# A change to a kernel

A Trainium2 kernel in raw Bass. Each change is traced through the code before it is run; then its result is given, and at the end why.

## The inputs

The reference program's inputs, by name, type and shape:

~~~text
x: float32 [32, 512, 512]
ctx_1024: float32 [32, 512, 512]
itok_SxS2_0_2016: int32 [512, 512]
L0_xattn_igate_w: float32 [8, 1536]
L0_xattn_igate_b: float32 [8]
L0_xattn_fgate_w: float32 [8, 1536]
L0_xattn_fgate_b: float32 [8]
L0_xattn_rpe: float32 [2017, 512]
L0_xattn_ln_w: float32 [512]
L0_xattn_ln_b: float32 [512]
L0_ffn_base_w: float32 [512, 512]
L0_ffn_base_b: float32 [512]
L0_ffn_gate_w: float32 [10, 512]
L0_ffn_lora_A: float32 [8, 16, 512]
L0_ffn_lora_B: float32 [8, 512, 16]
~~~

## The kernel

This version passes the check below. Parts that the changes do not touch are left out, as marked.

~~~python
from contextlib import ExitStack
import concourse.bass as bass
from concourse import mybir
P = 128
F32 = mybir.dt.float32
I32 = mybir.dt.int32
U32 = mybir.dt.uint32
ALU = mybir.AluOpType
ACT = mybir.ActivationFunctionType
AX_X = mybir.AxisListType.X
BANK = 512
LN_EPS = 1e-5
NORM_EPS = 1e-6
ROUTE_SCALING = 2.0
class Stage:
    BEFORE = 3
    def __init__(self, sem, steps):
        self.sem, self.steps = sem, list(steps)
        self.number = {s: n + 1 for n, s in enumerate(self.steps)}
        self.n = len(self.steps)
        self.taken = 0
    def start(self, engine):
        engine.sem_inc(self.sem, self.BEFORE * self.n)
# ... lines 24 to 29 left out
    def at(self, rnd, name, back=0):
        return self.sem, self.done(rnd, name, back)
    def inc(self, name):
        return self.sem, self.step(name)
class Line:
    def __init__(self, sem, steps):
        self.sem, self.steps = sem, list(steps)
        self.number = {s: n + 1 for n, s in enumerate(self.steps)}
        self.taken = 0
    def inc(self, name):
        assert self.steps[self.taken] == name, (name, self.steps[self.taken])
        self.taken += 1
        return self.sem, 1
    def at(self, name):
        return self.sem, self.number[name]
class TwoRounds:
# ... lines 46 to 49 left out
    def start(self, engine):
        self.early.start(engine)
        self.late.start(engine)
    def at(self, rnd, name, back=0):
        return self.part(name).at(rnd, name, back)
    def inc(self, name):
        return self.part(name).inc(name)
class Round:
    def __init__(self, k, c):
        self.b, self.par, self.half = k * 2 + c, c % 2, k + c // 2
def build(nc, x, ctxt, hops, igate_w, igate_b, fgate_w, fgate_b, rpe, ln_w, ln_b,
          base_w, base_b, gate_w, lora_A, lora_B, out):
    B, S, DIM = x.shape
    NH = igate_w.shape[0]
    DH = DIM // NH
    KT = DIM // P
    ST = S // P
    E_ALL = gate_w.shape[0]
    E, RANK = lora_A.shape[0], lora_A.shape[1]
    ER = E * RANK
    HPT = P // DH
    assert HPT == 2 and ER == P and B * HPT * 2 == P and ST == 4 and KT == 4
    VG = P // B
    SEG_GROUPS = P // VG
    GROUPS = S // VG
# ... lines 75 to 80 stand in the diff
    Q_OFF = {3: 0, 0: 512, 2: 640, 1: 1024}
    CAUSAL = P * ST * (ST + 1) // 2
    BLOCKS = [[(0, 0), (0, 1), (0, 2), (0, 3)], [(1, 1), (1, 2), (1, 3), (3, 3)], [(2, 2), (2, 3)]]
    RUNS = [[(0, 0, 4 * P)], [(1, 0, 3 * P), (3, 3 * P, P)], [(2, 0, 2 * P)]]
    WIDTH = [4 * P, 4 * P, 2 * P]
    UNITS = len(BLOCKS) * (NH // HPT)
    DECAYS = 4
    DOUBLES = UNITS // 2
    VC = DH - 1
    def Z_SECOND(z):
        return z[:, ER + E_ALL:ER + E_ALL + E]
    with ExitStack() as ctx:
        def sem(name):
            return ctx.enter_context(nc.semaphore(name))
        psum = ctx.enter_context(nc.psum_tensor("psum", [P, 8 * BANK], F32))
        ARENA = 51900
        arena = ctx.enter_context(nc.sbuf_tensor("arena", [P, ARENA], F32))
        top = [0]
        def place(n):
            top[0] += n
            assert top[0] <= ARENA, top[0]
            return arena[:, top[0] - n:top[0]]
        def bank(n, width=BANK):
            return psum[:, n * BANK:n * BANK + width]
        ident = place(P)
        base_wT = place(KT * DIM).rearrange("p (k o) -> p k o", k=KT)
        route_wT = place(KT * (ER + E_ALL)).rearrange("p (k o) -> p k o", k=KT)
        lora_bT = place(DIM)
        gate_qT = place(KT * GR).rearrange("p (k g) -> p k g", k=KT)
        gate_cT = place(KT * GR).rearrange("p (k g) -> p k g", k=KT)
        ln_w1 = place(DIM)
        ln_b_all = place(DIM)
        base_b_all = place(DIM)
        one = place(1)
        eps_col = place(1)
        experts = place(E_ALL)
        g_b = place(1)
        after_constants = top[0]
        hopsT = place(ST * S).rearrange("p (t v) -> p t v", t=ST)
        x_group = [place(DIM) for _ in range(X_BUFS)]
        x_norm = place(DIM)
        x_stats = place(8)
        q_turned = [place(KT * VG * B) for _ in range(2)]
# ... lines 124 to 134 stand in the diff
        lora_a_raw = place(DIM)
        gate_raw = place(DIM)
        lora_b_raw = place(KT * ER).rearrange("p (t e r) -> p t e r", t=KT, e=E)
        mgate_raw = place(3 * DIM)
        mgate_sum = place(DIM)
        top[0] = after_constants
        xq = [place(DIM) for _ in range(ST)]
        xq_norm = [place(DIM) for _ in range(2)]
        xq_stats = [place(16) for _ in range(2)]
        context = place(ST * DIM).rearrange("p (t d) -> p t d", t=ST)
        value_mean = [place(NH) for _ in range(2)]
        values = [place(ST * DIM).rearrange("p (t h c) -> p t h c", t=ST, h=NH) for _ in range(2)]
        qT = [place(KT * S).rearrange("p (k s) -> p k s", k=KT) for _ in range(2)]
        kT = [place(KT * S).rearrange("p (k s) -> p k s", k=KT) for _ in range(2)]
        top_pair = [place(HPT * S) for _ in range(2)]
        hop_in = [place(HPT * CAUSAL).rearrange("p (e c) -> p e c", e=HPT) for _ in range(2)]
        decay = [place(HPT * 4 * P).rearrange("p (e c) -> p e c", e=HPT) for _ in range(DECAYS)]
        attT = place(S)
        att = [place(ST * DIM).rearrange("p (t h c) -> p t h c", t=ST, h=NH) for _ in range(2)]
# ... lines 154 to 158 left out
        x_res = [place(DIM) for _ in range(2)]
        att_w = place(DIM).rearrange("p (h d) -> p h d", h=NH)
        x1 = [place(DIM) for _ in range(2)]
        x1_b = [place(DIM) for _ in range(2)]
        ffn_x = place(DIM)
        ffn_xT = [place(DIM).rearrange("p (k s) -> p k s", k=KT) for _ in range(2)]
        mixT = place(P)
        mix = place(P)
        out_tile = [place(DIM) for _ in range(2)]
        g_z, g_m, g_l, g_c, g_zi, g_rows, g_ctx = [place(S) for _ in range(7)]
        statT = [place(ST * GR).rearrange("p (t g) -> p t g", t=ST) for _ in range(2)]
        f_stats = place(16)
        route = place(64)
        hop_dram = [[nc.dram_tensor(f"hop_products_{s}_{c}", (NH * B, DIAG, P * s + DIAG * (c + 1)), F32).ap()
                     for c in range(QUARTERS)] for s in range(ST)]
        top_dram = nc.dram_tensor("gate_rows", (B, NH, S), F32).ap()
        hops_loaded = sem("hops_loaded")
        weights_loaded = sem("weights_loaded")
        gate_rows_zero = sem("gate_rows_zero")
        mgates_loaded = sem("mgates_loaded")
        pool_setup = sem("pool_setup")
        dve_setup = sem("dve_setup")
        pe_setup = sem("pe_setup")
        setup_evac = sem("setup_evac")
        x_group_loaded = [sem(f"x_group_loaded{i}") for i in range(X_BUFS)]
        hop_stored = [sem(f"hop_stored{c}") for c in range(QUARTERS)]
# ... lines 185 to 191 stand in the diff
        keys_zero = sem("unwritten_keys_zero")
        TURN_BANKS = [0, 1, 2]
        QUERY_BANK = 7
        quarters = range(QUARTERS)
        FULL = BODIES - 1
        def partner(k):
            return k if k == FULL else FULL - 1 - k
        GROUP = []
        TWO_TILES = ((3, 0), (2, 1))
        for two in TWO_TILES:
            for first in range(2):
                for k in range(BODIES):
                    GROUP += [(two[(c + first) % 2], c, partner(k) if c % 2 else k) for c in quarters]
        def turn_steps(n, v):
            return [("turn", n, v, t) for t in range(GROUP[n][0])]
        def whole_blocks(n):
            s, c, k = GROUP[n]
# ... lines 209 to 211 left out
        def own_keys(n):
            return VG * (GROUP[n][2] + 1)
        def pack_steps(n):
            return [("pack", n - n % 2)] if GROUP[n][2] != FULL else []
        def packed_groups(n):
            return [(n, 0), (n + 1, VG * own_keys(n))]
        def gathers_diag(n):
            return whole_blocks(n) + (n % 2 == 0 and GROUP[n][2] != FULL)
        def last_of_buffer(n):
            return (pack_steps(n) if n % 2 == 0 else []) or diag_steps(n)
        def hop_order(n):
            order = ([] if n else diag_steps(n)) + ([] if n % 2 else pack_steps(n)) + turn_steps(n, 0) + turn_steps(n, 1)
            for v in range(VG):
                if v == VG - 1 and n + 1 < GROUPS:
                    order += diag_steps(n + 1)
                order.append(("prod", n, v))
                if v + 2 < VG:
                    order += turn_steps(n, v + 2)
            return order
# ... lines 231 to 241 stand in the diff
        def evacuated_by(step, part):
            return step[0] == "prod" or turned_number[step] % 2 == part
        def turn_bank(step):
            return bank(TURN_BANKS[turned_number[step] % len(TURN_BANKS)])
        def bank_before(step):
            i = turned_number[step] - len(TURN_BANKS)
            return [turned_tiles[i]] if i >= 0 else []
        pe_h = Line(sem("pe_h"), hop_line)
        dve_h = Line(sem("dve_h"), [o for o in hop_line if evacuated_by(o, 0)])
        act_h = Line(sem("act_h"), [o for o in hop_line if evacuated_by(o, 1)])
        xq_loaded = [sem(f"xq_loaded{t}") for t in range(ST)]
        ctx_loaded = sem("ctx_loaded")
        top_stored = sem("top_stored")
        top_loaded = [sem(f"top_loaded{i}") for i in range(2)]
        tiles = range(ST)
        pairs = range(NH // HPT)
# ... lines 258 to 282 left out
        act_o = Stage(sem("act_o"), [(n, p) for p in pairs for n in ("turned", "copy", "square")])
        pe_o = Stage(sem("pe_o"), [("back", p) for p in pairs])
        dve_o = Stage(sem("dve_o"), [(n, p) for p in pairs for n in ("sum", "sq_sum")] +
# ... lines 286 to 292 left out
        dve_f_steps, act_f_steps, pe_f_steps = [[[], []] for _ in range(3)]
# ... lines 294 to 320 left out
                pe_f_steps[part].append(("base", d - 3))
            if 2 <= d < DOUBLES:
                pe_f_steps[part].append(("route", d - 2))
        dve_f = TwoRounds(*(Stage(sem(f"dve_f{i}"), dve_f_steps[i]) for i in range(2)))
        act_f = TwoRounds(*(Stage(sem(f"act_f{i}"), act_f_steps[i]) for i in range(2)))
        pe_f = TwoRounds(*(Stage(sem(f"pe_f{i}"), pe_f_steps[i]) for i in range(2)))
        pool_f_steps = []
        for t in tiles:
            pool_f_steps += [("x1_b", t - 1)] if t else []
            pool_f_steps += [(n, t) for n in ("x_b", "scale", "weight")]
        pool_f_steps.append(("x1_b", ST - 1))
        pool_f = Stage(sem("pool_f"), pool_f_steps)
        x_groups = x.rearrange("b (g v) d -> g v b d", v=VG)
        x_tiles = x.rearrange("b (t p) d -> b t p d", p=P)
        out_tiles = out.rearrange("b (t p) d -> (b t) p d", p=P)
        ctx_tiles = ctxt.rearrange("b (t p) d -> b p t d", p=P)
        top_rows = top_dram.rearrange("b h s -> b (h s)")
# ... lines 338 to 344 stand in the diff
                         hopsT[:, t, :].bitcast(I32), 1.0, False))
        for k in range(KT):
            jobs.append(([base_raw[:, t, k * P:(k + 1) * P] for t in range(KT)], P, P, base_wT[:, k, :], 1.0, False))
        jobs.append(([lora_a_raw[:, k * P:(k + 1) * P] for k in range(KT)], P, ER, route_wT[:, :, 0:ER], 1.0, True))
        jobs.append(([gate_raw[0:E_ALL, k * P:(k + 1) * P] for k in range(KT)], E_ALL, E_ALL,
                     route_wT[:, :, ER:ER + E_ALL], 1.0, True))
        jobs.append(([lora_b_raw[:, t, :, :].rearrange("p e r -> p (e r)") for t in range(KT)], P, P,
                     lora_bT, ROUTE_SCALING, False))
        jobs.append(([mgate_raw[0:GR, k * P:(k + 1) * P] for k in range(KT)], GR, GR, gate_qT, 1.0, True))
        K_SCALE = float(DH) ** -0.5
        jobs.append(([mgate_sum[0:GR, k * P:(k + 1) * P] for k in range(KT)], GR, GR, gate_cT, 1.0 / K_SCALE, True))
        N_WEIGHTS = 16 * 9
        block = ctx.enter_context(nc.Block())
        def hops_over(engine):
            for line in (pe_h, dve_h, act_h):
                engine.wait_ge(*line.at(line.steps[-1]))
            for c in range(QUARTERS):
                engine.wait_ge(hop_stored[c], 32 * (GROUPS // QUARTERS + 1))
            engine.wait_ge(dve_q.sem, dve_q.done(GROUPS - 1, "norm"))
            engine.wait_ge(pe_q.sem, pe_q.done(GROUPS - 1, "turn"))
            engine.wait_ge(act_q.sem, act_q.done(GROUPS - 1, "copy"))
# ... lines 366 to 371 left out
        def batch_loop(engine, run):
# ... lines 373 to 382 left out
        def hop_copy(engine, copy, line, o, part):
            n = o[1]
            s, c, k = GROUP[n]
            engine.wait_ge(*pe_h.at(o))
            if o[0] == "diag":
                at = P * s + DIAG * o[2]
                copy(rowsT[c % 2][:, :, :, at:at + DIAG],
                     turn_bank(o).rearrange("p (k v m) -> p v k m", k=KT, v=VG)).then_inc(*line.inc(o))
            elif o[0] == "pack":
                for m, first in packed_groups(n):
                    ms, mc, mk = GROUP[m]
                    at = P * ms + DIAG * mc
                    last = copy(rowsT[mc % 2][:, :, :, at:at + own_keys(m)],
                                turn_bank(o).rearrange("p (k w) -> p k w", k=KT)[
                                    :, :, first:first + VG * own_keys(m)].rearrange("p k (v m) -> p v k m", v=VG))
                last.then_inc(*line.inc(o))
            elif o[0] == "turn":
                copy(rowsT[c % 2][:, o[2], :, o[3] * P:(o[3] + 1) * P],
                     turn_bank(o).rearrange("p (k m) -> p k m", k=KT)).then_inc(*line.inc(o))
# ... lines 402 to 412 stand in the diff
                sp.sem_inc(hop_stored[c], 32)
            for i in range(2):
                sp.sem_inc(out_stored[i], 32)
            sp.dma_start(hops_raw.bitcast(I32).rearrange("p (t m) -> p t m", t=ST),
                         hops.rearrange("(t p) m -> p t m", p=P)).then_inc(hops_loaded, 16)
            sp.dma_start(base_raw, base_o).then_inc(weights_loaded, 16)
            sp.dma_start(lora_a_raw, lora_A.rearrange("e r d -> (e r) d")).then_inc(weights_loaded, 16)
            sp.dma_start(gate_raw[0:E_ALL, :], gate_w[:, :]).then_inc(weights_loaded, 16)
            for t in range(KT):
                sp.dma_start(lora_b_raw[:, t, :, :],
                             lora_B.rearrange("e (t o) r -> t o e r", t=KT)[t]).then_inc(weights_loaded, 16)
            sp.dma_start(ln_w1, ln_w.partition_broadcast(P)).then_inc(weights_loaded, 16)
            sp.dma_start(ln_b_all, ln_b.partition_broadcast(P)).then_inc(weights_loaded, 16)
            sp.wait_ge(gate_rows_zero, 2)
            for dst, src in ((mgate_raw[0:NH, :], igate_w[:, :]), (mgate_raw[FG:GR, :], fgate_w[:, :]),
                             (g_b[0:NH, :], igate_b.rearrange("(h o) -> h o", o=1)),
                             (g_b[FG:GR, :], fgate_b.rearrange("(h o) -> h o", o=1)),
                             (base_b_all, base_b.partition_broadcast(P))):
                sp.dma_start(dst, src).then_inc(mgates_loaded, 16)
            def load_packs(half):
                for n in range(half * GROUPS // 2, (half + 1) * GROUPS // 2, 2):
                    if pack_steps(n):
                        for m, first in packed_groups(n):
                            s, c, k = GROUP[m]
                            row, key, w = P * s + DIAG * c + VG * k, P * s + DIAG * c, own_keys(m)
                            sp.dma_start(pack_lists[first:first + VG * w, n // 2:n // 2 + 1],
                                         hops[row:row + VG, key:key + w].rearrange("v (m o) -> v m o", o=1)).then_inc(
                                packs_loaded[half], 16)
            def load_group(n):
                for v in range(VG):
                    sp.dma_start(x_group[n % X_BUFS][v * B:(v + 1) * B, :], x_groups[rows_of(n), v, :, :]).then_inc(
                        x_group_loaded[n % X_BUFS], 16)
            for n in range(X_BUFS):
                load_group(n)
            for half in range(2):
                load_packs(half)
            sp.wait_ge(setup_evac, len(jobs))
            for n in range(GROUPS):
                s, c, k = GROUP[n]
                width = VG * hop_width(n)
                for m in (0, 1) if n == 0 else (n + 1,):
                    if m + X_BUFS < GROUPS:
# ... lines 455 to 461 stand in the diff
                sp.wait_ge(pool_p.sem, pool_p.done(r.b, ("center", ST - 1), 1))
                sp.dma_start(context, ctx_tiles[r.b, :, :, :]).then_inc(ctx_loaded, 16)
            def load_queries(r):
                sp.wait_ge(dve_p.sem, dve_p.done(r.b, ("norm", ST - 1), 1))
                for t in tiles:
                    sp.dma_start(xq[t], x_tiles[r.b, t, :, :]).then_inc(xq_loaded[t], 16)
            def load_hop(r, p, query_tiles):
                sp.wait_ge(pe_a.sem, pe_a.done(r.b, ("score", (3 * p - 4) % UNITS), 1 if p < 2 else 0))
                for i in query_tiles:
                    for c in quarters:
                        sp.dma_start(hop_in[p % 2][c * DIAG:(c + 1) * DIAG, :,
                                                   Q_OFF[i]:Q_OFF[i] + P * i + DIAG * (c + 1)],
                                     hop_load[i][c][p, r.b, :, :, :]).then_inc(hop_loaded[p % 2], 16)
            def load_top(r, p):
                sp.wait_ge(act_a.sem, act_a.done(r.b, ("exp", (3 * p - 4) % UNITS), 1 if p < 2 else 0))
                if p == 0:
                    sp.wait_ge(top_stored, r.b * 16 + 16)
                two = slice(HPT * S * p, HPT * S * (p + 1))
                sp.dma_start(top_pair[p % 2], top_rows[r.b, two].partition_broadcast(P)).then_inc(top_loaded[p % 2], 16)
            def load_residual(r, t):
                sp.wait_ge(*dve_f.at(r.b, ("x1", (t - 2) % ST), 1 if t < 2 else 0))
                sp.dma_start(x_res[t % 2], x_tiles[r.b, t, :, :]).then_inc(xr_loaded[t % 2], 16)
            def store_out(r, t):
                tile = r.b * ST + t
                sp.wait_ge(*dve_f.at(r.b, ("out", t)))
                sp.dma_start(out_tiles[tile, :, :], out_tile[t % 2]).then_inc(out_stored[t % 2], 16)
            def run(rn, rp, ra, rf, rg):
                if rp and not ra:
                    load_context(rp)
                    load_queries(rp)
                    sp.wait_ge(dve_setup, 10)
                    sp.wait_ge(pool_setup, 4)
# ... lines 494 to 518 left out
                if rp:
# ... lines 520 to 522 left out
                    sp.wait_ge(dve_p.sem, dve_p.done(rp.b, "cmax"))
                    sp.dma_start(top_dram[rp.b, :, :], g_z[0:NH, :]).then_inc(top_stored, 16)
# ... lines 525 to 533 left out
            batch_loop(sp, run)
            for i in range(2):
                sp.wait_ge(out_stored[i], 16 * (2 * B) + 32)
        @block.gpsimd
        def _(pool):
# ... lines 539 to 550 left out
            pool.wait_ge(setup_evac, ST)
            groups = hopsT.bitcast(I32).rearrange("p t (g v) -> p g t v", v=VG)
            for n in range(GROUPS):
                s, c, k = GROUP[n]
                here = groups[:, rows_of(n), 0:s, :] if s else None
                here_diag = diag_lists[:, s, c, k, :]
                if n % (GROUPS // 2) == 0:
                    half = n // (GROUPS // 2)
                    pool.wait_ge(lists_ready, (half + 1) * 2 * QUARTERS * VG)
                    pool.wait_ge(packs_loaded[half], 16 * 2 * sum(
                        1 for m in range(half * GROUPS // 2, (half + 1) * GROUPS // 2, 2) if pack_steps(m)))
                if n >= 2:
                    pool.wait_ge(*pe_h.at(last_of_buffer(n - 2)[-1]))
                for j in range(gathers_diag(n)):
                    own = here_diag[:, j:j + 1] if j < whole_blocks(n) else pack_lists[:, n // 2:n // 2 + 1]
                    nc.gpsimd.indirect_dma_start(
                        out=rows_diag[c % 2][:, j, :], out_offset=None, in_=rpe[:, :],
# ... lines 568 to 580 stand in the diff
                def mask_future(r, u):
                    pool.wait_ge(act_a.sem, act_a.done(r.b, ("exp", u)))
                    d = decay[u % DECAYS]
                    if u % 3 == 1:
                        for at in (0, 3 * P):
                            last = nc.gpsimd.affine_select(out=d[:, :, at:at + P], in_=d[:, :, at:at + P],
                                                           compare_op=ALU.is_ge, fill=0.0, base=0,
                                                           pattern=[[0, HPT], [1, P]], channel_multiplier=-1)
                    else:
                        last = nc.gpsimd.affine_select(out=d[:, :, 0:P], in_=d[:, :, 0:P], compare_op=ALU.is_ge,
                                                       fill=0.0, base=0, pattern=[[0, HPT], [1, P]],
                                                       channel_multiplier=-1)
                    last.then_inc(pool_a.sem, pool_a.step(("mask", u)))
                def with_bias(r, t):
                    pool.wait_ge(*dve_f.at(r.b, ("x1", t)))
                    pool.wait_ge(*dve_f.at(r.b, ("out", (t - 2) % ST), 1 if t < 2 else 0))
                    nc.gpsimd.tensor_tensor(x1_b[t % 2], x1[t % 2], base_b_all, ALU.add).then_inc(
                        *pool_f.inc(("x1_b", t)))
                def scale(r, t):
                    pool.wait_ge(xr_loaded[t % 2], r.b * 32 + 16 * (t // 2 + 1))
                    nc.gpsimd.tensor_tensor(x_res[t % 2], x_res[t % 2], ln_b_all, ALU.add).then_inc(
                        *pool_f.inc(("x_b", t)))
# ... lines 603 to 605 left out
                    nc.gpsimd.tensor_tensor(att_w, att[r.par][:, t, :, :],
                                            head_rs[:, t, :].unsqueeze(2).to_broadcast([P, NH, DH]),
                                            ALU.mult).then_inc(*pool_f.inc(("scale", t)))
                    pool.wait_ge(*pool_f.at(r.b, ("scale", t)))
                    flat = att_w.rearrange("p h d -> p (h d)")
                    nc.gpsimd.tensor_tensor(flat, flat, ln_w1, ALU.mult).then_inc(*pool_f.inc(("weight", t)))
# ... lines 612 to 656 left out
        def _(act):
            def rstd(stage, rnd, ln, power, dst, variance, scale=1.0):
                nc.scalar.activation(dst, variance, ACT.Ln, bias=eps_col, scale=scale).then_inc(*stage.inc(ln))
                act.wait_ge(*stage.at(rnd, ln))
                nc.scalar.activation(dst, dst, ACT.Exp, scale=-0.5).then_inc(*stage.inc(power))
# ... lines 662 to 671 left out
                rstd(act_q, g, "ln", "rstd", x_stats[:, 7:8], x_stats[:, 7:8])
            def turned(par, g):
                act.wait_ge(pe_q.sem, pe_q.done(g, "turn"))
                nc.scalar.copy(q_turned[par], bank(QUERY_BANK)).then_inc(act_q.sem, act_q.step("copy"))
            act.wait_ge(dve_setup, 2)
            queries(0, 0)
            act.wait_ge(keys_zero, 3)
            for n in range(GROUPS):
                more = n + 1 < GROUPS
                if more:
                    stats(n + 1)
                for o in hop_order(n):
                    if o == ("prod", n, VG - 2) and more:
                        if n:
                            act.wait_ge(*pe_h.at(("prod", n - 1, VG - 1)))
                        turned((n + 1) % 2, n + 1)
                    if evacuated_by(o, 1):
# ... lines 689 to 695 stand in the diff
                    act.wait_ge(pe_p.sem, pe_p.done(rp.b, ("c", t)))
                    if t == 0:
                        act.wait_ge(pe_a.sem, pe_a.done(rp.b, ("score", UNITS - 1), 2))
                    nc.scalar.mul(kT[rp.par][:, :, t * P:(t + 1) * P],
                                  bank(C_BANK[t]).rearrange("p (k s) -> p k s", k=KT), K_SCALE).then_inc(
                        act_p.sem, act_p.step(("c", t)))
                def queries(t):
                    act.wait_ge(pe_p.sem, pe_p.done(rp.b, ("x", t)))
                    if t == 0:
                        act.wait_ge(pe_a.sem, pe_a.done(rp.b, ("score", UNITS - 1), 2))
                    nc.scalar.copy(qT[rp.par][:, :, t * P:(t + 1) * P],
                                   bank(X_BANK[t]).rearrange("p (k s) -> p k s", k=KT)).then_inc(
                        act_p.sem, act_p.step(("x", t)))
                def root(r, t):
                    act.wait_ge(dve_p.sem, dve_p.done(r.b, ("mean", t)))
                    st = xq_stats[t % 2]
                    rstd(act_p, r.b, ("ln", t), ("rstd", t), st[:, 7:8], st[:, 7:8])
                def unit_decay(r, u):
# ... lines 714 to 719 left out
                    for e in range(HPT):
                        h = HPT * p + e
                        for j, at, width in RUNS[k]:
                            last = nc.scalar.activation(decay[u % DECAYS][:, e, at:at + width],
                                                        top_pair[p % 2][:, e * S + j * P:e * S + j * P + width],
                                                        ACT.Exp, bias=statT[r.par][:, j, h:h + 1], scale=-1.0)
                    last.then_inc(act_a.sem, act_a.step(("exp", u)))
                def pair_turned(r, p):
                    act.wait_ge(pe_a.sem, pe_a.done(r.b, ("value", 3 * p + 2)))
                    act.wait_ge(pe_o.sem, pe_o.done(r.b, ("back", (p - 1) % 4), 1 if p < 1 else 0))
                    nc.scalar.copy(attT, bank(pair_bank(p))).then_inc(act_o.sem, act_o.step(("turned", p)))
                def pair_out(r, p):
                    got = bank(pair_bank(p)).rearrange("p (t e c) -> p t e c", t=ST, e=HPT)
# ... lines 733 to 736 left out
                    nc.scalar.copy(att[r.par][:, :, HPT * p:HPT * (p + 1), :], got).then_inc(
                        act_o.sem, act_o.step(("copy", p)))
# ... lines 739 to 747 left out
                def ffn_norm(r, t):
                    act.wait_ge(*dve_f.at(r.b, ("mean", t)))
                    nc.scalar.mul(f_stats[:, 8:9], f_stats[:, 6:7], -1.0).then_inc(*act_f.inc(("minus", t)))
                    rstd(act_f, r.b, ("ln", t), ("rstd", t), f_stats[:, 7:8], f_stats[:, 7:8])
                    act.wait_ge(*act_f.at(r.b, ("rstd", t)))
                    nc.scalar.mul(f_stats[:, 8:9], f_stats[:, 8:9], f_stats[:, 7:8]).then_inc(
                        *act_f.inc(("shift", t)))
                    act.wait_ge(*act_f.at(r.b, ("shift", t)))
                    act.wait_ge(*pe_f.at(r.b, ("turn", (t - 1) % ST), 1 if t < 1 else 0))
                    nc.scalar.activation(ffn_x, x1[t % 2], ACT.Identity, bias=f_stats[:, 8:9],
                                         scale=f_stats[:, 7:8]).then_inc(*act_f.inc(("norm", t)))
                def second_weight(r, t):
                    act.wait_ge(*dve_f.at(r.b, ("top", t)))
                    nc.scalar.activation(route[:, 2:3], route[:, 8:9], ACT.Exp, bias=route[:, 9:10],
                                         scale=-1.0).then_inc(*act_f.inc(("exp", t)))
                def mix_turned(r, t):
                    act.wait_ge(*pe_f.at(r.b, ("mix", t)))
                    act.wait_ge(*pe_f.at(r.b, ("base", (t - 1) % ST), 1 if t < 1 else 0))
                    nc.scalar.copy(mixT, bank(7)[:, MIX_AT:MIX_AT + P]).then_inc(*act_f.inc(("mixT", t)))
                def ffn_turned(r, t):
                    act.wait_ge(*pe_f.at(r.b, ("turn", t)))
                    act.wait_ge(*pe_f.at(r.b, ("base", (t - 2) % ST), 1 if t < 2 else 0))
                    nc.scalar.copy(ffn_xT[t % 2].rearrange("p k s -> p (k s)"), bank(7)).then_inc(
                        *act_f.inc(("xT", t)))
                def gate_context():
                    act.wait_ge(pe_p.sem, pe_p.done(rp.b, "gates"))
                    act.wait_ge(dve_p.sem, dve_p.done(rp.b, "a", 1))
                    nc.scalar.copy(g_ctx[0:GR, :], bank(6)[2 * FG:2 * FG + GR, :]).then_inc(
# ... lines 776 to 788 left out
                def gate_columns():
# ... lines 790 to 792 left out
                    nc.scalar.copy(statT[rp.par],
                                   bank(6).rearrange("p (t s) -> p t s", t=ST)[:, :, 0:GR]).then_inc(
# ... lines 795 to 896 left out
        def _(dve):
# ... lines 898 to 905 left out
            nc.vector.tensor_copy(hops_f, hops_raw.bitcast(I32).rearrange("p (t m) -> p t m", t=ST)).then_inc(
                dve_setup, 1)
            def evacuate(which):
                for n in which:
                    srcs, rows_in, cols, dst, scale, split = jobs[n]
                    dve.wait_ge(pe_setup, n + 1)
                    src = bank(n % 8, len(srcs) * cols)
# ... lines 913 to 916 left out
            def diag_list(s):
                for j in quarters:
                    own = hopsT.bitcast(I32)[j * DIAG:(j + 1) * DIAG, s, s * P:(s + 1) * P].rearrange(
                        "m (c k v) -> m c k v", c=QUARTERS, v=VG)
                    for v in range(VG):
                        nc.vector.tensor_copy(diag_lists[v * DIAG:(v + 1) * DIAG, s, j:QUARTERS, :, j],
                                              own[:, j:QUARTERS, :, v]).then_inc(lists_ready, 1)
# ... lines 924 to 929 left out
            nc.vector.tensor_tensor(mgate_sum[0:GR, :], mgate_raw[0:GR, DIM:2 * DIM], mgate_raw[0:GR, 2 * DIM:3 * DIM],
# ... lines 931 to 949 left out
            for n in range(GROUPS):
                more = n + 1 < GROUPS
# ... lines 952 to 964 left out
            def run(rn, rp, ra, rf, rg):
# ... lines 966 to 986 left out
                def gates_1():
                    dve.wait_ge(act_p.sem, act_p.done(rp.b, "gctx"))
                    nc.vector.scalar_tensor_tensor(g_zi[0:GR, :], bank(6)[0:GR, :], g_b[0:GR, :], g_ctx[0:GR, :],
# ... lines 990 to 995 left out
                def gates_2():
# ... lines 997 to 1002 left out
                    nc.vector.tensor_tensor_scan(g_c[0:NH, :], one[0:NH, :].to_broadcast([NH, S]), g_m[0:NH, :], 0.0, ALU.mult,
# ... lines 1004 to 1017 left out
                def unit_weights(u):
                    dve.wait_ge(pe_a.sem, pe_a.done(ra.b, ("score", u)))
                    dve.wait_ge(pool_a.sem, pool_a.done(ra.b, ("mask", u)))
                    width = WIDTH[u % 3]
                    got = psum[:, (u % 2) * 2 * BANK:(u % 2 + 1) * 2 * BANK].rearrange("p (e c) -> p e c", e=HPT)
                    d = decay[u % DECAYS][:, :, 0:width]
                    nc.vector.tensor_tensor(d, got[:, :, 0:width], d, ALU.mult).then_inc(
                        dve_a.sem, dve_a.step(("mul", u)))
                def pair_sums(r, p):
                    two = slice(HPT * p, HPT * (p + 1))
                    got = bank(pair_bank(p)).rearrange("p (t e c) -> p t e c", t=ST, e=HPT)
                    dve.wait_ge(act_o.sem, act_o.done(r.b, ("square", p)))
                    nc.vector.tensor_reduce(head_sum[:, :, two], got[:, :, :, 0:VC], AX_X, ALU.add).then_inc(
                        dve_o.sem, dve_o.step(("sum", p)))
# ... lines 1032 to 1060 left out
                def output(r, t):
# ... lines 1062 to 1064 left out
                    nc.vector.tensor_tensor(out_tile[t % 2], bank(6), x1_b[t % 2], ALU.add).then_inc(
                        *dve_f.inc(("out", t)))
                def router(r, t):
                    Z = bank(7)[:, 0:ER + E_ALL]
                    scores = Z[:, ER:ER + E_ALL]
                    second = Z_SECOND(bank(7))
# ... lines 1071 to 1076 left out
                    nc.vector.max(top8, scores).then_inc(*dve_f.inc(("top", t)))
                    then("top")
                    nc.vector.max_index(where8, top8, scores).then_inc(*dve_f.inc(("where", t)))
                    then("where")
                    nc.vector.tensor_reduce(which, where8[:, 0:2].unsqueeze(2), AX_X, ALU.max).then_inc(
                        *dve_f.inc(("which", t)))
                    then("which")
                    dve.wait_ge(*act_f.at(r.b, ("exp", t)))
                    nc.vector.tensor_scalar(second, experts[:, 0:E], which[:, 1:2], gap, ALU.is_equal,
                                            ALU.mult).then_inc(*dve_f.inc(("second", t)))
                    then("second")
                    nc.vector.scalar_tensor_tensor(weight, experts[:, 0:E], which[:, 0:1], second, ALU.is_equal,
                                                   ALU.add).then_inc(*dve_f.inc(("both", t)))
                    then("both")
                    nc.vector.tensor_reduce(den, weight, AX_X, ALU.add).then_inc(*dve_f.inc(("pick", t)))
                    then("pick")
                    nc.vector.scalar_tensor_tensor(dz, den, 0.0, den, ALU.is_le, ALU.add).then_inc(*dve_f.inc(("guard", t)))
                    then("guard")
                    nc.vector.reciprocal(rd, dz).then_inc(*dve_f.inc(("rpick", t)))
                    then("rpick")
                    dve.wait_ge(*pe_f.at(r.b, ("mix", (t - 1) % ST), 1 if t < 1 else 0))
                    nc.vector.scalar_tensor_tensor(mix.rearrange("p (e r) -> p e r", e=E),
                                                   Z[:, 0:ER].rearrange("p (e r) -> p e r", e=E), rd,
                                                   weight.unsqueeze(2).to_broadcast([P, E, RANK]), ALU.mult,
                                                   ALU.mult).then_inc(*dve_f.inc(("mix", t)))
                def layer(r, t):
# ... lines 1103 to 1105 left out
                    nc.vector.tensor_tensor(x1[i], att_w.rearrange("p h d -> p (h d)"), x_res[i],
                                            ALU.add).then_inc(*dve_f.inc(("x1", t)))
                    dve.wait_ge(*dve_f.at(r.b, ("x1", t)))
                    nc.vector.bn_stats(f_stats[:, 0:6], x1[i]).then_inc(*dve_f.inc(("stats", t)))
                    dve.wait_ge(*dve_f.at(r.b, ("stats", t)))
                    dve.wait_ge(*act_f.at(r.b, ("norm", (t - 1) % ST), 1 if t < 1 else 0))
                    nc.vector.bn_aggr(f_stats[:, 6:8], f_stats[:, 0:6]).then_inc(*dve_f.inc(("mean", t)))
# ... lines 1113 to 1192 left out
        def _(pe):
# ... lines 1194 to 1198 left out
            for n, (srcs, rows_in, cols, dst, scale, split) in enumerate(jobs):
# ... lines 1200 to 1203 left out
                for i, src in enumerate(srcs):
                    last = nc.tensor.transpose(bank(n % 8)[:, i * cols:(i + 1) * cols], src,
# ... lines 1206 to 1208 left out
            def queries(g):
                pe.wait_ge(dve_q.sem, dve_q.done(g, "norm"))
                pe.wait_ge(act_q.sem, act_q.done(g, "copy", 1))
                for k in range(KT):
                    last = nc.tensor.transpose(bank(QUERY_BANK)[:, k * P:(k + 1) * P], x_norm[:, k * P:(k + 1) * P], ident)
                last.then_inc(pe_q.sem, pe_q.step("turn"))
            queries(0)
            def copied(steps):
                for part, line in ((0, dve_h), (1, act_h)):
                    own = [o for o in steps if evacuated_by(o, part)]
                    if own:
                        pe.wait_ge(*max((line.at(o) for o in own), key=lambda at: at[1]))
            for n in range(GROUPS):
                s, c, k = GROUP[n]
                width = hop_width(n)
                qt = q_turned[n % 2].rearrange("p (k v b) -> p k v b", k=KT, v=VG)
                for o in hop_order(n):
                    if o[0] in ("diag", "pack"):
                        i = o[1] % 2
                        j = o[2] if o[0] == "diag" else whole_blocks(o[1])
                        pe.wait_ge(gathered_diag[i][j],
                                   16 * sum(1 for m in range(i, o[1] + 1, 2) if gathers_diag(m) > j))
# ... lines 1231 to 1238 stand in the diff
                            last = nc.tensor.transpose(turn_bank(o)[:, q * P:(q + 1) * P],
                                                       own[:, q * P:(q + 1) * P], ident)
                    else:
                        v = o[2]
                        if v == 1 and n + 1 < GROUPS:
                            queries(n + 1)
                        if v == 0:
                            pe.wait_ge(act_q.sem, act_q.done(n, "copy"))
                        of = [("prod", n, v - 2)] if v >= 2 else [("prod", n - 1, v + 2)] if n else []
                        copied(of + diag_steps(n) + pack_steps(n) + turn_steps(n, v))
                        for p in range(KT):
                            for e in range(HPT):
                                at = (3 + 2 * (v % 2) + e) * BANK
                                half = slice(e * DH, (e + 1) * DH)
                                last = nc.tensor.matmul(
                                    psum[p * B:(p + 1) * B, at:at + width],
                                    qt[half, p, v, :], rowsT[c % 2][half, v, p, 0:width], start=True, stop=True)
                    last.then_inc(*pe_h.inc(o))
            hops_over(pe)
            pe.wait_ge(dve_setup, 10)
            def run(rn, rp, ra, rf, rg):
                def turn(b, src):
                    for k in range(KT):
                        last = nc.tensor.transpose(bank(b)[:, k * P:(k + 1) * P], src[:, k * P:(k + 1) * P], ident)
                    return last
                def turn_context(t):
                    if t == 0:
                        pe.wait_ge(ctx_loaded, rp.b * 16 + 16)
                        if rf:
                            pe.wait_ge(dve_o.sem, dve_o.done(rf.b, ("sum", 2)))
# ... lines 1269 to 1282 left out
                def gates():
                    pe.wait_ge(act_p.sem, act_p.done(rp.b, ("x", ST - 1)))
                    for k in range(KT):
                        for lo, w, src in ((0, gate_qT, qT[rp.par]), (2 * FG, gate_cT, kT[rp.par])):
                            last = nc.tensor.matmul(bank(6)[lo:lo + GR, :], w[:, k, :], src[:, k, :],
                                                    start=(k == 0), stop=(k == KT - 1))
                    last.then_inc(pe_p.sem, pe_p.step("gates"))
                def gate_stats():
# ... lines 1291 to 1294 left out
                    for k in range(KT):
                        last = nc.tensor.transpose(bank(6)[:, k * P:k * P + GR], g_rows[0:GR, k * P:(k + 1) * P],
                                                   ident[0:GR, 0:GR])
                    last.then_inc(pe_p.sem, pe_p.step("stats"))
                def scores(u):
# ... lines 1300 to 1304 left out
                    for n, (j, col, width) in enumerate(RUNS[k]):
                        for e in range(HPT):
                            half = slice(e * DH, (e + 1) * DH)
                            nc.tensor.matmul(psum[:, at[e] + col:at[e] + col + width],
                                             kT[ra.par][half, p, j * P:(j + 1) * P],
                                             qT[ra.par][half, p, j * P:j * P + width],
                                             start=(n == 0), stop=False, skip_group_check=True)
                def hop_scores(u):
                    p, k = u // 3, u % 3
                    at = [((u % 2) * 2 + e) * BANK for e in range(HPT)]
                    if k == 0:
                        pe.wait_ge(hop_loaded[p % 2], (ra.b * 2 + p // 2 + 1) * (16 * ST * QUARTERS))
                    for n, (j, i) in enumerate(BLOCKS[k]):
# ... lines 1318 to 1323 left out
                def weigh(u):
# ... lines 1325 to 1329 left out
                    if k == 0:
                        pe.wait_ge(dve_o.sem, dve_o.done(ra.b, ("sum", (p - 2) % 4), 1 if p < 2 else 0))
                    pe.wait_ge(dve_a.sem, dve_a.done(ra.b, ("mul", u)))
                    for n, (j, at, width) in enumerate(RUNS[k]):
                        for e in range(HPT):
                            last = nc.tensor.matmul(psum[e * DH:(e + 1) * DH,
                                                         pair_bank(p) * BANK + j * P:pair_bank(p) * BANK + j * P + width],
                                                    values[ra.par][:, j, HPT * p + e, :],
                                                    decay[u % DECAYS][:, e, at:at + width],
# ... lines 1339 to 1343 left out
                def turn_mix(r, t):
                    pe.wait_ge(*dve_f.at(r.b, ("mix", t)))
                    nc.tensor.transpose(bank(7)[:, MIX_AT:MIX_AT + P], mix, ident).then_inc(*pe_f.inc(("mix", t)))
                def turn_ffn(r, t):
# ... lines 1348 to 1355 left out
                    turn(7, ffn_x).then_inc(*pe_f.inc(("turn", t)))
                def routes(r, t):
                    pe.wait_ge(*act_f.at(r.b, ("xT", t)))
                    for k in range(KT):
                        last = nc.tensor.matmul(bank(7)[:, 0:ER + E_ALL], ffn_xT[t % 2][:, k, :],
                                                route_wT[:, k, :], start=(k == 0), stop=(k == KT - 1))
                    last.then_inc(*pe_f.inc(("route", t)))
                def base(r, t):
# ... lines 1364 to 1372 left out
                    for k in range(KT):
# ... lines 1374 to 1377 left out
                        nc.tensor.matmul(bank(6), ffn_xT[t % 2][:, k, :], base_wT[:, k, :], start=(k == 0), stop=False)
# ... lines 1379 to 1381 left out
                    nc.tensor.matmul(bank(6), mixT, lora_bT, start=False, stop=True).then_inc(*pe_f.inc(("base", t)))
# ... lines 1383 to 1427 left out
def kernel(**inputs):
# ... lines 1429 to 1438 left out
    for i, (shape, dtype) in enumerate(_OUTS):
# ... lines 1440 to 1444 left out
~~~

## The check

Each version is built for the chip and then run in the instruction-level simulator with its race detector on. The run must end, and the outputs must be finite and agree with the reference within bounds. A version can fail by a data race, a semaphore race, a deadlock, NaN or inf, wrong values, a read of memory that it has not written, or a refusal by the build. The simulator fills memory that was never written with NaN and refuses most reads of bytes that still belong to an earlier tile. The race detector takes semaphore waits and drains, with what follows from them, as order. Queue order serves between TensorE's matmuls and transposes, except in the row-tile case below; on another engine it does not order a compute instruction's write after an earlier compute instruction's read, whatever the distance. It also counts as data races, when nothing orders them, two engines on one PSUM bank and 32-partition quadrant, reads included; two matmuls from different row tiles of one tiling mode into one bank and quadrant; and two Pool instructions in which different Q7 cores both read or both write the same 16 partitions, the cores being counted from each operand's start partition. A wait on an engine's compute instruction covers its earlier compute instructions. Most reads of SBUF or PSUM bytes last written under another tensor's name are refused, padding included.

## Change 1, to the kernel above

~~~diff
--- before.py
+++ after.py
@@ -75,6 +75,7 @@
     QUARTERS = 4
     X_BUFS = 3
     DIAG = P // QUARTERS
+    ROW_SETS = 6
     BODIES = SEG_GROUPS // QUARTERS
     FG = 32
     GR = FG + NH
@@ -124,11 +125,11 @@
         diag_lists = place(ST * QUARTERS * BODIES * QUARTERS).bitcast(I32).rearrange(
             "p (s c k j) -> p s c k j", s=ST, c=QUARTERS, k=BODIES)
         pack_lists = place(GROUPS // 2).bitcast(I32)
-        rows = [place((ST - 1) * DIM).rearrange("p (t d) -> p t d", t=ST - 1) for _ in range(VG)]
+        rows = [place((ST - 1) * DIM).rearrange("p (t d) -> p t d", t=ST - 1) for _ in range(ROW_SETS)]
         rows_diag = [place((3 + i) * DIM).rearrange("p (j d) -> p j d", j=3 + i) for i in range(2)]
         rowsT = [place(VG * KT * (S - DIAG * (1 - i))).rearrange("p (v k m) -> p v k m", v=VG, k=KT) for i in range(2)]
         after_hops_small = top[0]
-        hop_out = [place(2 * VG * (S - DIAG * (QUARTERS - 1 - c))) for c in range(QUARTERS)]
+        hop_out = [place(2 * VG * w) for w in (S, S, S // 2, S // 2)]
         top[0] = after_hops_small
         hops_raw = place(ST * S)
         base_raw = place(KT * DIM).rearrange("p (t d) -> p t d", t=KT)
@@ -185,7 +186,7 @@
         dve_q = Stage(sem("dve_q"), ["stats", "mean", "norm"])
         pe_q = Stage(sem("pe_q"), ["turn"])
         act_q = Stage(sem("act_q"), ["ln", "rstd", "copy"])
-        gathered = [sem(f"gathered{v}") for v in range(VG)]
+        gathered = [sem(f"gathered{i}") for i in range(ROW_SETS)]
         gathered_diag = [[sem(f"gathered_diag{i}_{j}") for j in range(3 + i)] for i in range(2)]
         lists_ready = sem("diag_lists_ready")
         packs_loaded = [sem(f"pack_lists_loaded{i}") for i in range(2)]
@@ -231,11 +232,19 @@
         def hop_width(n):
             s, c, k = GROUP[n]
             return P * s + DIAG * (c + 1)
+        def out_of(n):
+            s, c, k = GROUP[n]
+            return c // 2 + (0 if s >= 2 else 2)
         def rows_of(n):
             s, c, k = GROUP[n]
             return SEG_GROUPS * s + c * BODIES + k
-        def tiles_before(n):
-            return next((m for m in range(n - 1, -1, -1) if GROUP[m][0]), None)
+        row_sets = [(n, v) for n in range(GROUPS) if GROUP[n][0] for v in range(VG)]
+        set_number = {nv: i for i, nv in enumerate(row_sets)}
+        def uses_of_set(n, v):
+            i = set_number[n, v]
+            return row_sets[i % ROW_SETS:i + 1:ROW_SETS]
+        def set_of(n, v):
+            return set_number[n, v] % ROW_SETS
         hop_line = [o for n in range(GROUPS) for o in hop_order(n)]
         turned_tiles = [o for o in hop_line if o[0] != "prod"]
         turned_number = {o: i for i, o in enumerate(turned_tiles)}
@@ -338,7 +347,7 @@
         hop_store = [[d.rearrange("(i p) (k v) m -> i k p (v m)", p=P, v=VG) for d in ds] for ds in hop_dram]
         hop_load = [[d.rearrange("(e p b) v m -> p b v e m", b=B, e=HPT) for d in ds] for ds in hop_dram]
         base_o = base_w.rearrange("(t p) d -> p t d", p=P)
-        hops_f = hop_out[3][:, 0:ST * S].rearrange("p (t d) -> p t d", t=ST)
+        hops_f = hop_out[1][:, 0:ST * S].rearrange("p (t d) -> p t d", t=ST)
         jobs = []
         for t in range(ST):
             jobs.append(([hops_f[:, u, t * P:(t + 1) * P] for u in range(ST)], P, P,
@@ -402,11 +411,11 @@
             else:
                 v = o[2]
                 if v == 0:
-                    engine.wait_ge(hop_stored[c], 32 * (n // QUARTERS + 1))
+                    engine.wait_ge(hop_stored[out_of(n)], 32 * (n // QUARTERS + 1))
                 i = 1 - part
                 width = hop_width(n)
                 lo = (i * VG + v) * width
-                copy(hop_out[c][:, lo:lo + width], bank(3 + 2 * (v % 2) + i, width)).then_inc(*line.inc(o))
+                copy(hop_out[out_of(n)][:, lo:lo + width], bank(3 + 2 * (v % 2) + i, width)).then_inc(*line.inc(o))
         @block.sync
         def _(sp):
             for c in range(QUARTERS):
@@ -455,7 +464,8 @@
                         sp.wait_ge(dve_q.sem, dve_q.done(m, "norm"))
                         load_group(m + X_BUFS)
                 sp.wait_ge(*dve_h.at(("prod", n, VG - 1)))
-                sp.dma_start(hop_store[s][c][1, k, :, :], hop_out[c][:, width:2 * width]).then_inc(hop_stored[c], 16)
+                sp.dma_start(hop_store[s][c][1, k, :, :], hop_out[out_of(n)][:, width:2 * width]).then_inc(
+                    hop_stored[out_of(n)], 16)
             hops_over(sp)
             def load_context(r):
                 sp.wait_ge(pe_p.sem, pe_p.done(r.b, ("c", ST - 1), 1))
@@ -568,13 +578,13 @@
                         in_offset=bass.IndirectOffsetOnAxis(ap=own.bitcast(U32), axis=0),
                     ).then_inc(gathered_diag[c % 2][j], 16)
                 for v in range(VG if s else 0):
-                    if tiles_before(n) is not None:
-                        pool.wait_ge(*pe_h.at(turn_steps(tiles_before(n), v)[-1]))
+                    if len(uses_of_set(n, v)) > 1:
+                        pool.wait_ge(*pe_h.at(turn_steps(*uses_of_set(n, v)[-2])[-1]))
                     for t in range(s):
                         nc.gpsimd.indirect_dma_start(
-                            out=rows[v][:, t, :], out_offset=None, in_=rpe[:, :],
+                            out=rows[set_of(n, v)][:, t, :], out_offset=None, in_=rpe[:, :],
                             in_offset=bass.IndirectOffsetOnAxis(ap=here[:, t, v:v + 1].bitcast(U32), axis=0),
-                        ).then_inc(gathered[v], 16)
+                        ).then_inc(gathered[set_of(n, v)], 16)
             hops_over(pool)
             nc.gpsimd.memset(hop_in[1], 0.0).then_inc(pool_setup, 1)
             def run(rn, rp, ra, rf, rg):
@@ -689,7 +699,8 @@
                         hop_copy(act, nc.scalar.copy, act_h, o, 1)
                 s, c, k = GROUP[n]
                 act.wait_ge(*act_h.at(("prod", n, VG - 1)))
-                act.dma_start(hop_store[s][c][0, k, :, :], hop_out[c][:, 0:VG * hop_width(n)]).then_inc(hop_stored[c], 16)
+                act.dma_start(hop_store[s][c][0, k, :, :], hop_out[out_of(n)][:, 0:VG * hop_width(n)]).then_inc(
+                    hop_stored[out_of(n)], 16)
             hops_over(act)
             def run(rn, rp, ra, rf, rg):
                 def keys(t):
@@ -1231,8 +1242,8 @@
                         own = rows_diag[i][:, j, :]
                     elif o[0] == "turn":
                         if o[3] == 0:
-                            pe.wait_ge(gathered[o[2]], 16 * sum(GROUP[m][0] for m in range(n + 1)))
-                        own = rows[o[2]][:, o[3], :]
+                            pe.wait_ge(gathered[set_of(n, o[2])], 16 * sum(GROUP[m][0] for m, _ in uses_of_set(n, o[2])))
+                        own = rows[set_of(n, o[2])][:, o[3], :]
                     if o[0] != "prod":
                         copied(bank_before(o))
                         for q in range(KT):
~~~

### Trace

1. The hunks, in order.
- Constants: `ROW_SETS = 6` is added.
- Arena: `rows` goes from VG buffers to 6, and `hop_out` widths become (S, S, S//2, S//2).
- Semaphores: `gathered` goes from 4 to 6.
- Helpers: `out_of`, `row_sets`, `set_number`, `uses_of_set` and `set_of` are new, and `tiles_before` is gone.
- `hops_f` moves from `hop_out[3]` to `hop_out[1]`.
- `hop_copy`: the buffer and the `hop_stored` index become `out_of(n)`.
- SP store of half 1: same index change.
- Pool gathers: the wait, the destination and the semaphore go by set.
- ACT store of half 0: same index change.
- PE: the `gathered` wait and the source go by set.

2. Sizes. `B * HPT * 2 == P` gives B = 32, so VG = 4. ST = KT = 4 gives S = DIM = 512. SEG_GROUPS = 32, GROUPS = 128, BODIES = 8, DIAG = 32. The group order makes n % 4 equal c. For n 0..31, even c has s = 3 and odd c has s = 0; for 32..63 these swap. For 64..95, even c has s = 2 and odd c has s = 1; for 96..127 these swap.

3. Does `out_of` use every buffer once in four groups? For n = 0..3 it gives 0, 2, 1, 3. For n = 32..35: 2, 0, 3, 1. For n = 64..67: 0, 2, 1, 3. For n = 124..127: 2, 0, 3, 1. Each block of four is a permutation.
The wait `32 * (n // QUARTERS + 1)` therefore meets the initial 32 plus both 16-increments from every earlier use. At n = 0 it wants 32; at n = 33 (buffer 0, eight earlier uses) 32 * 9 = 288 = 32 + 256; at n = 127 it wants 1024 = 32 + 31 * 32. `hops_over` wants 32 * 33 = 1056, all of them. Counts agree, and each wait needs every increment issued so far.

4. Do the widths fit? s = 3 reaches 384 + 128 = 512, in buffers 0 and 1, 8 * 512 = 4096 words. s <= 1 reaches 256, in buffers 2 and 3, 8 * 256 = 2048 words. The top index (1 * 4 + 3) * width + width = 8 * width stays inside in both cases.

5. Row sets. There are 96 groups with s > 0, so 384 entries. Entries 0..3 are (0, 0..3), 4 and 5 are (2, 0) and (2, 1), and entry 6 is (2, 2) on set 0. `uses_of_set(2, 2)` is [(0, 0), (2, 2)], so Pool waits for `turn_steps(0, 0)[-1]`, the PE's last read of set 0. PE waits for `gathered[0]` >= 16 * (3 + 3) = 96, exactly the six gathers. The last entry, 383, is (127, 3) on set 5; its [-2] is entry 377, (125, 1), s = 2 there. The gather before reuse is always consumed, so no second DMA fills an earlier count.
Could it deadlock? Pool waits on a turn six entries earlier in the PE's own order. Before `("prod", n, 3)` the PE needs diag(n + 1), which Pool issues after all four sets of n. Beyond the waits that the change leaves as they were, those need only turns of entries that precede them by six, in earlier groups. This closes.

6. Arena total, in words. Constants: 128 + 2048 + 4 * (128 + E_ALL) + 512 + 320 + 1536 + 3 + E_ALL, which is 5059 + 5 * E_ALL. Then hopsT 2048, x_group 1536, x_norm 512, x_stats 8, q_turned 1024, diag_lists 512, pack_lists 64, rows 9216, rows_diag 3584, rowsT 16 * (480 + 512) = 15872: 34376. `hop_out` is 12288. The sum is 51723 + 5 * E_ALL words, or 206892 + 20 * E_ALL bytes, against 51900 words (207600 bytes). It fits for E_ALL up to 35. The inputs list `L0_ffn_gate_w` as [10, 512], so `E_ALL` = 10, which gives 51773. Growth over the old layout is 3072 - 2560 = 512 words.

7. What else lives under `hop_out`? After it comes `top[0] = after_hops_small`, and the raw weights are placed over the same words. Offsets from `after_hops_small`: hops_raw 0..2048, base_raw 2048..4096, lora_a_raw 4096..4608, gate_raw 4608..5120, lora_b_raw 5120..5632, mgate_raw 5632..7168, mgate_sum 7168..7680.
The old `hop_out[3]` began at 8 * (416 + 448 + 480) = 10752, beyond 7680, so `hops_f` was clear of all of them.
The new `hop_out[1]` begins at 2 * 4 * 512 = 4096. `hops_f` is its first 2048 words, 4096..6144. It lies over all of lora_a_raw, gate_raw and lora_b_raw, and over the first 512 words of mgate_raw.

8. Does an order or a dead lifetime save that overlap? SP issues `sp.dma_start(lora_a_raw, ...)` and the `lora_b_raw` loads with no wait printed before them; they follow the hops and base loads, with the `gate_raw` load between them. DVE runs `nc.vector.tensor_copy(hops_f, hops_raw...)` into the same words on all 128 partitions. SP waits for nothing from DVE before the lora loads, so they cannot be ordered after the copy. Ordering them before it would need a DVE wait that covers them, such as one on `weights_loaded`, in the left-out lines 898 to 905.
Even then the content fails: PE jobs 0..3 read `hops_f` and later jobs read `lora_a_raw`, `gate_raw` and `lora_b_raw` from the same words, while each is written once. The Trainium skill's DMA page says completion is not FIFO per issuing engine and that the completion semaphore is the order available, so the place of these loads behind the hops load does not order them against the copy.

9. A second pair: SP loads `mgate_raw[0:NH, :]` after `gate_rows_zero` reaches 2. PE reads `hops_f` words 5632..6144 on those partitions for the hops transposes. The printed part shows no SP wait on PE or on `setup_evac` before these loads, so that pair is open too.

10. Weighing. Ring counts, widths, set reuse and the space sum hold. The fault is the moved `hops_f`, which now aliases live weight staging. The DMA writes and the DVE write, as well as the PE reads, meet without an order in the setup phase, before any output exists. If an unseen wait did order the write pair, corrupted weights would give wrong values instead. The race detector is expected to report first, at the lora or gate load against the DVE copy.

Verdict before the run: it fails with a data race (chance of passing: 3 in 100).

### Result

The version failed with a data race.

~~~text
RaceCondition: Single-core race (core 0)
WRITE(arena) without proper synchronization with prior op WRITE(arena) which is DVE instruction #2, but this WRITE is only synchronized with DVE instructions through #0.
Prior Instruction I-20731 : DVE Memset out=[dt.float32@arena_set+45117:[[51900, 128], [1, 1536]]] mode=Const constant=0  update:S[gate_rows_zero]++1
Current Instruction I-20735 : DVE TensorCopy wait:S[hops_loaded]>=16 out=[dt.float32@arena_set+43581:[[51900, 128], [1, 2048]]] in=[dt.int32@arena_set+39485:[[51900, 128], [1, 2048]]]  update:S[dve_setup]++1
~~~

## Trying a fix

Step 7 found it: `hops_f` in `hop_out[1]` begins 4096 words after `hops_raw` (39485), at 43581, and its 2048 words end at 45629, past `mgate_raw` at 45117. DVE's Memset and TensorCopy meet there. `hops_f` needs 2048 words beyond the staging end, 47165.

~~~diff
--- before.py
+++ after.py
@@ -348,5 +348,5 @@
         hop_load = [[d.rearrange("(e p b) v m -> p b v e m", b=B, e=HPT) for d in ds] for ds in hop_dram]
         base_o = base_w.rearrange("(t p) d -> p t d", p=P)
-        hops_f = hop_out[1][:, 0:ST * S].rearrange("p (t d) -> p t d", t=ST)
+        hops_f = hop_out[3][:, 0:ST * S].rearrange("p (t d) -> p t d", t=ST)
         jobs = []
         for t in range(ST):
~~~

`hop_out[3]` now spans words 49725 to 51773: exactly the 2048 that `hops_f` needs, clear of all raw weights. Its first ring use is group 3, whose copies wait for `pe_h`, after the PE's setup transposes. The ring counts, six row sets and the 51900-word limit still hold by the trace. What remains is a second fault in the hop phase that the setup race hid, or an overlap in left-out lines; neither looks likely. Chance of passing: 93 in 100.

The patched version passed the check.

The run confirms that `hops_f` in `hop_out[3]` closes the race and that no second fault showed; the patched version was not run on a chip. The patch cures the fault: the view leaves the staging words and no wait is added. It takes back one line of the change and gives up no overlap; the six row sets, `out_of` and the new widths stay. By the printed sizes `hop_out[2]`, words 49725 - 2048 = 47677 to 49725, is also clear of the staging and holds the 2048 words; that variant was not run.

## Why change 1 failed

The rule comes from the message and the stated check: two writes to shared words, TensorE's matmuls and transposes apart, need a semaphore wait or a drain between them, directly or through other waits, even when both are on DVE, since DVE queue order alone does not count. Before the change the two writes named in the message went to disjoint words, so they needed no order.

On a chip the moved view can do harm too (not run). `hops_f` also covers `lora_a_raw`, `gate_raw` and `lora_b_raw`, each loaded once with no printed SP wait on DVE or PE. The copy can overwrite loaded weights, or the loads can overwrite hops before their transposes.

The trace in hindsight. Steps 7 and 8 decided it by placing `hops_f` over live weight staging.

Step 5 is false: "its [-2] is entry 377, (125, 1), s = 2 there". Entry 377 is (126, 1), where s = 1; the reuse argument still holds.

Step 10 is false in expecting the first report "at the lora or gate load against the DVE copy". The pair was a DVE memset over `mgate_raw` and the copy; step 9 came near with the `mgate_raw` load, but neither step named the memset, whose line is left out.

The space sum of step 6 holds: 39485 implies `E_ALL` = 10 and a total of 51773 of 51900 words. The overlap of step 9 is absent from the patched version.

To carry over. When a view is moved to another buffer in an arena whose offset is rewound, compute its new start and end and compare them with every tensor placed over the same words, including those the same engine clears. An overlap is safe only where the accesses that conflict are ordered and neither tensor's contents are still needed when the other is written.
